# A change to a kernel

A Trainium2 kernel in Tile for eight cores. Each change is traced through the code before it is run; then its result is given, and at the end why.

## The inputs

From the reference program:

~~~python
kernel_name = 'mk_sandwich_d1_jaxref_r8_c86aa6'
~~~

The reference program's inputs, by name, type and shape, before any split over the cores:

~~~text
L0_attn_x: bfloat16 [32, 256, 128]
L0_attn_wqkv: bfloat16 [128, 384]
L0_attn_wo: bfloat16 [128, 128]
L0_ffn_router_w: bfloat16 [4, 128, 4]
L0_ffn_router_b: bfloat16 [4, 4]
L0_ffn_ln_g: bfloat16 [4, 4, 128]
L0_ffn_ln_b: bfloat16 [4, 4, 128]
L0_ffn_w1: bfloat16 [4, 4, 128, 512]
L0_ffn_b1: bfloat16 [4, 4, 512]
L0_ffn_w2: bfloat16 [4, 4, 512, 128]
L0_ffn_b2: bfloat16 [4, 4, 128]
~~~

## The kernel

This version passes the check below. Lines that stand in the diff are not repeated here, as marked.

~~~python
import numpy as np
import ml_dtypes
import concourse.bass as bass
import concourse.tile as tile
from concourse import mybir
F32 = mybir.dt.float32
BF16 = mybir.dt.bfloat16
OP = mybir.AluOpType
AF = mybir.ActivationFunctionType
AX = mybir.AxisListType.X
EPS = 1e-5
# ... lines 12 to 18 stand in the diff
    keep = np.arange(P)[None, :] >= m
    mask = keep.astype(np.float32)
# ... lines 21 to 48 stand in the diff
        thr = cp.tile([P, 16], F32, name="thr")
# ... lines 50 to 80 stand in the diff
            if l == 0:
                for t in range(4):
                    nc.sync.dma_start(
# ... lines 84 to 105 stand in the diff
        )
        wq_v = wqkv[:, 0:128].rearrange("p (g j d) -> p g j d", g=4, j=4)
        pq_v = pcw[:, 0:128].rearrange("p (g j d) -> p g j d", g=4, j=4)
        wqz_v = wqz[:].rearrange("p v (g j d) -> p v g j d", g=4, j=4)
        for j in range(4):
            nc.vector.scalar_tensor_tensor(
# ... lines 112 to 122 stand in the diff
            for t in range(n):
                nc.vector.bn_stats(st[:, t, :], src(t))
                nc.vector.bn_aggr(mv[:, t, :], st[:, t, :])
            return mv
        def rstd_of(mv, n, tagp):
            ve = sp.tile([P, n], F32, name="ve", tag="ve" + tagp)
            rstd = sp.tile([P, n], F32, name="rstd", tag="rs" + tagp)
# ... lines 130 to 159 stand in the diff
                        start=True, stop=True,
                    )
                dst = qz[:, :, 2 * jj : 2 * jj + 2, :].rearrange("p t j n -> p j t n")
                if jj == 0:
# ... lines 164 to 174 stand in the diff
                else:
                    nc.tensor.matmul(pv[:, 128:256], xT[:, t, :], wkv[:, 128:256], start=True, stop=True)
                nc.scalar.activation(
# ... lines 178 to 447 stand in the diff
~~~

## The check

Each version is built for the chip and then run in the instruction-level simulator with its race detector on. The run must end, and the outputs must be finite and agree with the reference within bounds. A version can fail by a data race, a semaphore race, a deadlock, NaN or inf, wrong values, a read of memory that it has not written, or a refusal by the build. The simulator fills memory that was never written with NaN and refuses most reads of bytes that still belong to an earlier tile. Tile gives a tile its slot at its first write; tiles of one tag take their slots in the order in which the code first writes them, while other ready work may be reordered; a deadlock over slots is found when the kernel is built.

## Change 1, to the kernel above

~~~diff
--- before.py
+++ after.py
@@ -12,7 +12,12 @@
 L, E, H, F = 4, 4, 128, 512
 P = 128
 def input_shard_spec():
-    return {"L0_attn_x": (("core_a", "core_b", "hbm"), None, None)}
+    c8 = ("core_a", "core_b", "hbm")
+    return {
+        "L0_attn_x": (c8, None, None),
+        "L0_ffn_w1": (None, None, None, c8),
+        "L0_ffn_b1": (None, None, c8),
+    }
 def _consts():
     ident = np.eye(P, dtype=np.float32)
     m = np.arange(P)[:, None]
@@ -21,28 +26,34 @@
     neg = np.where(keep, 0.0, -1e38).astype(np.float32)
     bd = (np.arange(16)[None, :] == (m // 8)).astype(np.float32)
     bd = np.repeat(bd, 9, axis=1)
-    cat = np.concatenate([ident, mask, neg, bd], axis=1)
+    cat = np.concatenate([mask, neg, bd], axis=1)
     thr = np.zeros((P, 16), np.float32)
     for e in range(4):
         for f in range(4):
             thr[:, e * 4 + f] = -1e-37 if f < e else 0.0
-    return cat.astype(ml_dtypes.bfloat16), thr
+    return ident.astype(ml_dtypes.bfloat16), cat.astype(ml_dtypes.bfloat16), thr
 def kernel(tc, ins, outs):
     nc = tc.nc
     x_in = ins["L0_attn_x"]
     out = outs[0]
-    cat_np, thr_np = _consts()
+    id_np, cat_np, thr_np = _consts()
     NC_ = cat_np.shape[1]
+    FS = F // 8
     with (
         tc.sbuf_pool(name="const", bufs=1) as cp,
         tc.sbuf_pool(name="work", bufs=2) as wp,
-        tc.sbuf_pool(name="small", bufs=4) as sp,
-        tc.psum_pool(name="ps", bufs=2) as pp,
+        tc.sbuf_pool(name="small", bufs=6) as sp,
+        tc.psum_pool(name="psb", bufs=2) as ppb,
+        tc.psum_pool(name="psm", bufs=4) as ppm,
     ):
+        def big(shape, name):
+            return ppb.tile(shape, F32, name=name, tag="big")
+        def one(shape, name, dt=F32):
+            return ppm.tile(shape, dt, name=name, tag="m")
         xnat = cp.tile([P, 8, H], BF16, name="xnat")
         xv = x_in.rearrange("b (t p) h -> p (b t) h", p=P)
-        xres = [cp.tile([P, 4, H], BF16, name=f"xres{a}") for a in range(2)]
-        xrv = x_in.rearrange("b n h -> (b n) h").rearrange("(a p s) h -> a p s h", a=2, s=4)
+        xres = cp.tile([P, 4, 2, H], BF16, name="xres")
+        ident = cp.tile([P, P], BF16, name="ident")
         cat = cp.tile([P, NC_], BF16, name="cat")
         wqkv = cp.tile([P, 3 * H], BF16, name="wqkv")
         wo = cp.tile([P, H], BF16, name="wo")
@@ -50,31 +61,40 @@
         rw = cp.tile([P, L, E], BF16, name="rw")
         rb = cp.tile([P, L * E], BF16, name="rb")
         gb = cp.tile([32, H], BF16, name="gb")
-        b1s = cp.tile([P, F], BF16, name="b1s")
+        b1bc = cp.tile([P, 16, FS], BF16, name="b1bc")
         b2p = cp.tile([P, L, 4, H], BF16, name="b2p")
-        w1r = [cp.tile([P, E, F], BF16, name=f"w1r{l}") for l in range(L)]
+        w1r = cp.tile([P, 16, FS], BF16, name="w1r")
         w2 = [cp.tile([P, E, 4, H], BF16, name=f"w2_{l}") for l in range(L)]
+        nc.scalar.dma_start(ident[:], nc.inline_tensor(id_np, name="id_c")[:, :])
         nc.sync.dma_start(xnat[:, 0:4, :], xv[:, 0:4, :])
         nc.scalar.dma_start(wqkv[:], ins["L0_attn_wqkv"][:, :])
-        nc.scalar.dma_start(cat[:], nc.inline_tensor(cat_np, name="cat_c")[:, :])
+        nc.sync.dma_start(cat[:], nc.inline_tensor(cat_np, name="cat_c")[:, :])
         nc.sync.dma_start(xnat[:, 4:8, :], xv[:, 4:8, :])
-        nc.gpsimd.memset(b1s[:], 0.0)
-        nc.vector.memset(b2p[:], 0.0)
-        nc.gpsimd.dma_start(gb[0:16, :], ins["L0_ffn_ln_g"].rearrange("l e h -> (l e) h"))
-        nc.gpsimd.dma_start(gb[16:32, :], ins["L0_ffn_ln_b"].rearrange("l e h -> (l e) h"))
-        nc.gpsimd.dma_start(b1s[0:16, :], ins["L0_ffn_b1"].rearrange("l e f -> (l e) f"))
-        nc.sync.dma_start(xres[0][:], xrv[0])
-        nc.sync.dma_start(w1r[0][:], ins["L0_ffn_w1"][0].rearrange("e h f -> h e f"))
-        nc.scalar.dma_start(wo[:], ins["L0_attn_wo"][:, :])
-        nc.gpsimd.dma_start(rw[:], ins["L0_ffn_router_w"].rearrange("l h e -> h l e"))
+        nc.sync.dma_start(gb[0:16, :], ins["L0_ffn_ln_g"].rearrange("l e h -> (l e) h"))
+        nc.sync.dma_start(gb[16:32, :], ins["L0_ffn_ln_b"].rearrange("l e h -> (l e) h"))
+        nc.sync.dma_start(w1r[:], ins["L0_ffn_w1"].rearrange("l e h f -> h (l e) f"))
+        nc.gpsimd.dma_start(
+            b1bc[:].rearrange("p a f -> p (a f)"),
+            ins["L0_ffn_b1"].rearrange("l e f -> (l e f)").partition_broadcast(P),
+        )
+        nc.sync.dma_start(wo[:], ins["L0_attn_wo"][:, :])
+        nc.sync.dma_start(xres[:], x_in.rearrange("b (p s) h -> p b s h", s=2))
+        nc.sync.dma_start(thr[:], nc.inline_tensor(thr_np, name="thr_c")[:, :])
+        nc.sync.dma_start(rw[:], ins["L0_ffn_router_w"].rearrange("l h e -> h l e"))
         nc.gpsimd.dma_start(
             rb[:], ins["L0_ffn_router_b"].rearrange("l e -> (l e)").partition_broadcast(P)
         )
-        nc.gpsimd.dma_start(thr[:], nc.inline_tensor(thr_np, name="thr_c")[:, :])
-        nc.sync.dma_start(xres[1][:], xrv[1])
+        ones = cp.tile([P, P], BF16, name="ones")
+        nc.vector.memset(ones[:], 1.0)
+        mhalf = cp.tile([P, 8], F32, name="mhalf")
+        nc.vector.memset(mhalf[:], -0.5)
+        wqz = cp.tile([P, 4, P], BF16, name="wqz")
+        nc.gpsimd.memset(wqz[:], 0.0)
+        nc.gpsimd.memset(b2p[:], 0.0)
+        cmbp = [cp.tile([P, P], BF16, name=f"cmbp{a}") for a in range(3)]
+        for a in range(3):
+            nc.gpsimd.memset(cmbp[a][:], 0.0)
         for l in range(L):
-            if l > 0:
-                nc.sync.dma_start(w1r[l][:], ins["L0_ffn_w1"][l].rearrange("e h f -> h e f"))
             nc.sync.dma_start(
                 w2[l][:], ins["L0_ffn_w2"][l].rearrange("e (p c) h -> p e c h", c=4)
             )
@@ -84,22 +104,11 @@
                         b2p[4 * t : 4 * t + 4, :, t, :],
                         ins["L0_ffn_b2"].rearrange("l e h -> e l h"),
                     )
-        ident = cat[:, 0:128]
-        cmask = cat[:, 128:256]
-        nmask = cat[:, 256:384]
-        bdm = cat[:, 384:528]
-        ones = cp.tile([P, P], BF16, name="ones")
-        nc.gpsimd.memset(ones[:], 1.0)
-        mhalf = cp.tile([P, 8], F32, name="mhalf")
-        nc.gpsimd.memset(mhalf[:], -0.5)
-        wqz = cp.tile([P, 4, P], BF16, name="wqz")
-        nc.gpsimd.memset(wqz[:], 0.0)
-        cmbp = [cp.tile([P, P], BF16, name=f"cmbp{a}") for a in range(2)]
-        for a in range(2):
-            nc.gpsimd.memset(cmbp[a][:], 0.0)
-        nc.gpsimd.tensor_scalar(b1s[0:16, :], b1s[0:16, :], 1.0 / 128.0, 0.0, OP.mult, OP.add)
+        cmask = cat[:, 0:128]
+        nmask = cat[:, 128:256]
+        bdm = cat[:, 256:400]
         wkv = cp.tile([P, 256], BF16, name="wkv")
-        pcw = pp.tile([P, 384], F32, name="pcw", tag="y")
+        pcw = one([P, 384], "pcw")
         nc.tensor.matmul(pcw[:], ones[:], wqkv[:], start=True, stop=True)
         nc.vector.scalar_tensor_tensor(
             wkv[:], pcw[:, 128:384], -1.0 / 128.0, wqkv[:, 128:384], OP.mult, OP.add
@@ -112,11 +121,6 @@
                 wqz_v[:, j, :, j, :], pq_v[:, :, j, :], -1.0 / 128.0, wq_v[:, :, j, :],
                 OP.mult, OP.add,
             )
-        woc = cp.tile([P, H], BF16, name="woc")
-        wos = cp.tile([P, 1], F32, name="wos")
-        nc.vector.tensor_reduce(wos[:], wo[:], AX, OP.add)
-        nc.vector.tensor_scalar(wos[:], wos[:], -1.0 / 128.0, None, OP.mult)
-        nc.vector.tensor_scalar(woc[:], wo[:], wos[:], None, OP.add)
         def bn(src, n, tagp):
             st = sp.tile([P, n, 6], F32, name="st", tag="st" + tagp)
             mv = sp.tile([P, n, 2], F32, name="mv", tag="mv" + tagp)
@@ -130,30 +134,34 @@
             nc.gpsimd.tensor_scalar(ve[:], mv[:, :, 1], 1.0, EPS, OP.mult, OP.add)
             nc.gpsimd.tensor_tensor(rstd[:], ve[:], mhalf[:, 0:n], OP.pow)
             return ve, rstd
-        x1 = [cp.tile([P, 4, H], F32, name=f"x1_{a}") for a in range(2)]
-        X = [cp.tile([P, 4, H], F32, name=f"X{a}") for a in range(2)]
-        first = {}
-        def attn(a):
-            hs = slice(4 * a, 4 * a + 4)
+        x1 = cp.tile([P, 8, H], F32, name="x1")
+        X = cp.tile([P, 8, H], F32, name="X")
+        f_mup = cp.tile([P, 8], F32, name="f_mup")
+        f_r = cp.tile([P, 8], F32, name="f_r")
+        f_std = cp.tile([P, 8], F32, name="f_std")
+        f_nstd = cp.tile([P, 8], F32, name="f_nstd")
+        woc = cp.tile([P, H], BF16, name="woc")
+        def prep_wo():
+            wos = cp.tile([P, 1], F32, name="wos")
+            nc.vector.tensor_reduce(wos[:], wo[:], AX, OP.add)
+            nc.vector.tensor_scalar(wos[:], wos[:], -1.0 / 128.0, None, OP.mult)
+            nc.vector.tensor_scalar(woc[:], wo[:], wos[:], None, OP.add)
+        def prep(a):
             xT = wp.tile([P, 4, P], BF16, name="xT")
-            tp = pp.tile([P, 4, P], BF16, name="tp", tag="misc")
+            tp = one([P, 4, P], "tp", BF16)
             for t in range(4):
-                nc.tensor.transpose(tp[:, t, :], xnat[:, 4 * a + t, :], ident)
+                nc.tensor.transpose(tp[:, t, :], xnat[:, 4 * a + t, :], ident[:])
             nc.scalar.activation(xT[:], tp[:], AF.Copy)
             mv = bn(lambda t: xnat[:, 4 * a + t, :], 4, "a")
             ve, r = rstd_of(mv, 4, "a")
-            r2 = sp.tile([P, 4], F32, name="r2")
-            nc.vector.reciprocal(r2[:], ve[:])
-            se = sp.tile([P, 4], F32, name="se")
-            nc.vector.scalar_tensor_tensor(se[:], ve[:], EPS, r[:], OP.mult, OP.mult)
             xs = xT[:].rearrange("p t n -> p (t n)")
             kT = wp.tile([P, 4, P], BF16, name="kT")
             qz = wp.tile([P, 4, 4, P], BF16, name="qz")
-            pk = pp.tile([P, 4, P], F32, name="pk", tag="misc")
+            pk = one([P, 4, P], "pk")
             nc.tensor.matmul(pk[:].rearrange("p t n -> p (t n)"), wkv[:, 0:128], xs, start=True, stop=True)
             nc.scalar.activation(kT[:], pk[:], AF.Relu)
             for jj in range(2):
-                pq = pp.tile([P, 2, 4, P], F32, name="pq", tag="big")
+                pq = big([P, 2, 4, P], "pq")
                 for j2 in range(2):
                     nc.tensor.matmul(
                         pq[:, j2].rearrange("p t n -> p (t n)"), wqz[:, 2 * jj + j2, :], xs,
@@ -164,11 +172,15 @@
                     nc.scalar.activation(dst, pq[:], AF.Relu)
                 else:
                     nc.vector.tensor_scalar(dst, pq[:], 0.0, None, OP.max)
+            r2 = sp.tile([P, 4], F32, name="r2")
+            nc.vector.reciprocal(r2[:], ve[:])
+            se = sp.tile([P, 4], F32, name="se")
+            nc.vector.scalar_tensor_tensor(se[:], ve[:], EPS, r[:], OP.mult, OP.mult)
             v1 = wp.tile([P, 4, 16, 9], BF16, name="v1")
             ktok = wp.tile([P, 2, P], BF16, name="ktok")
             nc.gpsimd.tensor_copy(v1[:, :, :, 8], r[:].unsqueeze(2).to_broadcast([P, 4, 16]))
             for t in range(4):
-                pv = pp.tile([P, 256], F32, name="pv", tag="y")
+                pv = one([P, 256], "pv")
                 if t % 2 == 0:
                     nc.tensor.matmul(pv[:], xT[:, t, :], wkv[:], start=True, stop=True)
                     nc.scalar.activation(ktok[:, t // 2, :], pv[:, 0:128], AF.Relu)
@@ -178,270 +190,297 @@
                     v1[:, t, :, 0:8], pv[:, 128:256].rearrange("p (h d) -> p h d", d=8),
                     AF.Copy, scale=r2[:, t : t + 1],
                 )
-            kv = wp.tile([P, 2, 144], BF16, name="kv")
-            pkv = pp.tile([P, 2, 144], F32, name="pkv", tag="y")
-            for b in range(2):
-                nc.tensor.matmul(
-                    pkv[:, b, :], ktok[:, b, :], v1[:, 2 * b].rearrange("p h e -> p (h e)"),
-                    start=True, stop=True,
-                )
-            nc.vector.tensor_tensor(kv[:], pkv[:], bdm.unsqueeze(1).to_broadcast([P, 2, 144]), OP.mult)
-            yT_ps = pp.tile([P, 4, P], BF16, name="yTp", tag="misc")
-            yn = wp.tile([P, 4, H], BF16, name="yn")
-            for b in range(2):
-                py = pp.tile([P, 2, 16, 9], F32, name="py", tag="y")
-                for i in range(2):
-                    t = 2 * b + i
-                    sT = wp.tile([P, 4, 4, P], BF16, name="sT")
-                    psd = pp.tile([P, 2, 512], F32, name="psd", tag="big")
-                    psa = pp.tile([P, 2, 512], F32, name="psa", tag="big")
-                    for g in range(2, 4):
+            return kT, qz, v1, ktok, se
+        def batch(a, b, pr):
+            kT, qz, v1, ktok, se = pr
+            kv = wp.tile([P, 144], BF16, name="kv")
+            py = None
+            yn = wp.tile([P, 2, H], BF16, name="yn")
+            for i in range(2):
+                t = 2 * b + i
+                sT = wp.tile([P, 4, 4, P], BF16, name="sT", bufs=3)
+                psa = big([P, 2, 512], "psa")
+                psd = big([P, 2, 512], "psd")
+                for g in range(2, 4):
+                    nc.tensor.matmul(
+                        psa[:, g - 2, :].rearrange("p (j n) -> p j n", n=P), ident[:],
+                        nmask.unsqueeze(1).to_broadcast([P, 4, P]),
+                        start=True, stop=False, skip_group_check=True,
+                    )
+                for g in range(4):
+                    ps = psd if g < 2 else psa
+                    nc.tensor.matmul(
+                        ps[:, g % 2, :], kT[32 * g : 32 * g + 32, t, :],
+                        qz[32 * g : 32 * g + 32, t].rearrange("p j n -> p (j n)"),
+                        start=(g < 2), stop=True, tile_position=(32 * g, 0),
+                        skip_group_check=True,
+                    )
+                nc.vector.tensor_tensor(
+                    sT[:, 0:2].rearrange("p g j n -> p (g j) n"),
+                    psd[:].rearrange("p g (j n) -> p (g j) n", n=P),
+                    cmask.unsqueeze(1).to_broadcast([P, 8, P]),
+                    OP.mult,
+                )
+                nc.scalar.activation(
+                    sT[:, 2:4].rearrange("p g j n -> p g (j n)"), psa[:], AF.Relu
+                )
+                if i == 0:
+                    pkv = one([P, 144], "pkv")
+                    nc.tensor.matmul(
+                        pkv[:], ktok[:, b, :], v1[:, 2 * b].rearrange("p h e -> p (h e)"),
+                        start=True, stop=True,
+                    )
+                    nc.vector.tensor_tensor(kv[:], pkv[:], bdm, OP.mult)
+                    py = one([P, 2, 16, 9], "py")
+                if i == 1:
+                    for j in range(4):
                         nc.tensor.matmul(
-                            psa[:, g - 2, :].rearrange("p (j n) -> p j n", n=P), ident,
-                            nmask.unsqueeze(1).to_broadcast([P, 4, P]),
-                            start=True, stop=False, skip_group_check=True,
+                            py[:, i].rearrange("p h e -> p (h e)"), qz[:, t, j, :], kv[:],
+                            start=(j == 0), stop=False, skip_group_check=True,
                         )
-                    for g in range(4):
-                        ps = psd if g < 2 else psa
-                        nc.tensor.matmul(
-                            ps[:, g % 2, :], kT[32 * g : 32 * g + 32, t, :],
-                            qz[32 * g : 32 * g + 32, t].rearrange("p j n -> p (j n)"),
-                            start=(g < 2), stop=True, tile_position=(32 * g, 0),
-                            skip_group_check=True,
-                        )
-                    nc.vector.tensor_tensor(
-                        sT[:, 0:2].rearrange("p g j n -> p (g j) n"),
-                        psd[:].rearrange("p g (j n) -> p (g j) n", n=P),
-                        cmask.unsqueeze(1).to_broadcast([P, 8, P]),
-                        OP.mult,
-                    )
-                    nc.scalar.activation(
-                        sT[:, 2:4].rearrange("p g j n -> p g (j n)"), psa[:], AF.Relu
-                    )
-                    if i == 1:
-                        for j in range(4):
-                            nc.tensor.matmul(
-                                py[:, i].rearrange("p h e -> p (h e)"), qz[:, t, j, :], kv[:, b, :],
-                                start=(j == 0), stop=False, skip_group_check=True,
-                            )
-                    for hh in range(16):
-                        nc.tensor.matmul(
-                            py[:, i, hh, :], sT[:, hh // 4, hh % 4, :], v1[:, t, hh, :],
-                            start=(i == 0), stop=True, skip_group_check=True,
-                        )
-                den = sp.tile([P, 2, 16], F32, name="den")
-                nc.vector.tensor_tensor(
-                    den[:], py[:, :, :, 8],
-                    se[:, 2 * b : 2 * b + 2].unsqueeze(2).to_broadcast([P, 2, 16]), OP.add,
-                )
-                nc.vector.reciprocal(den[:], den[:])
-                nc.vector.tensor_tensor(
-                    yn[:, 2 * b : 2 * b + 2, :].rearrange("p t (h d) -> p (t h) d", d=8),
-                    py[:].rearrange("p t h e -> p (t h) e")[:, :, 0:8],
-                    den[:].rearrange("p t h -> p (t h)").unsqueeze(2).to_broadcast([P, 32, 8]),
-                    OP.mult,
-                )
-                for i in range(2):
-                    nc.tensor.transpose(yT_ps[:, 2 * b + i, :], yn[:, 2 * b + i, :], ident)
-            yT = wp.tile([P, 512], BF16, name="yT")
-            nc.scalar.activation(yT[:], yT_ps[:].rearrange("p t n -> p (t n)"), AF.Copy)
-            yTs = yT[:].rearrange("p (n s) -> p s n", s=4)
-            po = pp.tile([P, 4, H], F32, name="po", tag="misc")
-            for s in range(4):
+                for hh in range(16):
+                    nc.tensor.matmul(
+                        py[:, i, hh, :], sT[:, hh // 4, hh % 4, :], v1[:, t, hh, :],
+                        start=(i == 0), stop=True, skip_group_check=True,
+                    )
+            den = sp.tile([P, 2, 16], F32, name="den")
+            nc.vector.tensor_tensor(
+                den[:], py[:, :, :, 8],
+                se[:, 2 * b : 2 * b + 2].unsqueeze(2).to_broadcast([P, 2, 16]), OP.add,
+            )
+            nc.vector.reciprocal(den[:], den[:])
+            nc.vector.tensor_tensor(
+                yn[:].rearrange("p t (h d) -> p (t h) d", d=8),
+                py[:].rearrange("p t h e -> p (t h) e")[:, :, 0:8],
+                den[:].rearrange("p t h -> p (t h)").unsqueeze(2).to_broadcast([P, 32, 8]),
+                OP.mult,
+            )
+            tp2 = one([P, 2, P], "yTp", BF16)
+            for i in range(2):
+                nc.tensor.transpose(tp2[:, i, :], yn[:, i, :], ident[:])
+            yT = wp.tile([P, 256], BF16, name="yT")
+            nc.scalar.activation(yT[:], tp2[:].rearrange("p t n -> p (t n)"), AF.Copy)
+            yTs = yT[:].rearrange("p (n s) -> p s n", s=2)
+            po = one([P, 2, H], "po")
+            for s in range(2):
                 nc.tensor.matmul(po[:, s, :], yTs[:, s, :], woc[:], start=True, stop=True)
-            mv = bn(lambda t: po[:, t, :], 4, "o")
-            ve, r = rstd_of(mv, 4, "o")
-            for s in range(4):
+            bb = 2 * a + b
+            sl = slice(2 * bb, 2 * bb + 2)
+            mv = bn(lambda t: po[:, t, :], 2, "o")
+            ve, r = rstd_of(mv, 2, "o")
+            for s in range(2):
                 nc.vector.scalar_tensor_tensor(
-                    x1[a][:, s, :], po[:, s, :], r[:, s : s + 1], xres[a][:, s, :],
+                    x1[:, 2 * bb + s, :], po[:, s, :], r[:, s : s + 1], xres[:, bb, s, :],
                     OP.mult, OP.add,
                 )
-            mv = bn(lambda t: x1[a][:, t, :], 4, "x")
-            ve = sp.tile([P, 2, 4], F32, name="ve2")
-            rr = sp.tile([P, 2, 4], F32, name="rr2")
+            mv = bn(lambda t: x1[:, 2 * bb + t, :], 2, "x")
+            ve = sp.tile([P, 2, 2], F32, name="ve2")
+            rr = sp.tile([P, 2, 2], F32, name="rr2")
             nc.gpsimd.tensor_scalar(ve[:, 0], mv[:, :, 1], 1.0 + EPS, EPS * EPS, OP.mult, OP.add)
             nc.gpsimd.tensor_scalar(ve[:, 1], mv[:, :, 1], 1.0, EPS, OP.mult, OP.add)
             nc.gpsimd.tensor_tensor(
                 rr[:].rearrange("p a b -> p (a b)"), ve[:].rearrange("p a b -> p (a b)"),
-                mhalf[:], OP.pow,
-            )
-            sq = sp.tile([P, 4], F32, name="sq")
+                mhalf[:, 0:4], OP.pow,
+            )
+            nc.gpsimd.tensor_copy(f_r[:, sl], rr[:, 0])
+            sq = sp.tile([P, 2], F32, name="sq")
             nc.gpsimd.tensor_tensor(sq[:], ve[:, 0], rr[:, 0], OP.mult)
-            mup = sp.tile([P, 4], F32, name="mup0")
-            nc.gpsimd.tensor_tensor(mup[:], mv[:, :, 0], sq[:], OP.subtract)
-            std = sp.tile([P, 4], F32, name="std0")
-            nc.gpsimd.tensor_tensor(std[:], sq[:], rr[:, 1], OP.mult)
-            mup0 = sp.tile([P, 4], F32, name="mup00")
-            nc.gpsimd.tensor_scalar(mup0[:], std[:], -1.0, 0.0, OP.mult, OP.add)
-            nmr = sp.tile([P, 4], F32, name="nmr")
+            nc.gpsimd.tensor_tensor(f_mup[:, sl], mv[:, :, 0], sq[:], OP.subtract)
+            nc.gpsimd.tensor_tensor(f_std[:, sl], sq[:], rr[:, 1], OP.mult)
+            nc.gpsimd.tensor_scalar(f_nstd[:, sl], f_std[:, sl], -1.0, 0.0, OP.mult, OP.add)
+            nmr = sp.tile([P, 2], F32, name="nmr")
             nc.gpsimd.tensor_tensor(nmr[:], mv[:, :, 0], rr[:, 1], OP.mult)
             nc.gpsimd.tensor_scalar(nmr[:], nmr[:], -1.0, 0.0, OP.mult, OP.add)
-            for s in range(4):
+            for s in range(2):
                 nc.gpsimd.tensor_scalar(
-                    X[a][:, s, :], x1[a][:, s, :], rr[:, 1, s : s + 1], nmr[:, s : s + 1],
+                    X[:, 2 * bb + s, :], x1[:, 2 * bb + s, :], rr[:, 1, s : s + 1], nmr[:, s : s + 1],
                     OP.mult, OP.add,
                 )
-            first[a] = (x1[a], mup, rr[:, 0], std, mup0)
-        w1f = [cp.tile([P, E, 4, P], BF16, name=f"w1f{l}") for l in range(L)]
+        w1m = cp.tile([P, 16, 4, 16], BF16, name="w1m")
+        w1a = cp.tile([P, 8, 16, 4, 16], BF16, name="w1a")
         gT = cp.tile([P, 16], F32, name="gT")
         bT = cp.tile([P, 16], F32, name="bT")
         cs = cp.tile([P, 16], F32, name="cs")
-        def fold_prep():
-            pgb = pp.tile([P, 32], BF16, name="pgb", tag="y")
+        def fold(cc, sem):
+            pgb = one([P, 32], "pgb", BF16)
             nc.tensor.transpose(pgb[:], gb[:], ident[0:32, 0:32])
             nc.vector.tensor_copy(gT[:], pgb[:, 0:16])
             nc.vector.tensor_tensor(bT[:], pgb[:, 16:32], gT[:], OP.subtract)
             nc.vector.tensor_scalar(bT[:], bT[:], 1.0 / 128.0, None, OP.mult)
-            pcs = pp.tile([P, 16], F32, name="pcs", tag="y")
+            for h in range(2):
+                pf = one([P, 8, FS], "pf")
+                for k in range(8):
+                    le = 8 * h + k
+                    Cm = wp.tile([P, P], BF16, name="Cm", bufs=3)
+                    nc.gpsimd.tensor_scalar(
+                        Cm[:], ident[:], gT[:, le : le + 1], bT[:, le : le + 1], OP.mult, OP.add
+                    )
+                    nc.tensor.matmul(pf[:, k, :], Cm[:], w1r[:, le, :], start=True, stop=True)
+                for c in range(4):
+                    nc.vector.scalar_tensor_tensor(
+                        w1m[:, 8 * h : 8 * h + 8, c, :],
+                        b1bc[:, 8 * h : 8 * h + 8].rearrange("p l (i c) -> p l i c", c=4)[:, :, :, c],
+                        1.0 / 128.0,
+                        pf[:].rearrange("p l (i c) -> p l i c", c=4)[:, :, :, c],
+                        OP.mult, OP.add,
+                    )
+            inc = cc.remote_dma_broadcast_einops(
+                w1a[:].rearrange("p r l c i -> p r (l c i)"),
+                w1m[:].rearrange("p l c i -> p (l c i)"), remote_sem=sem,
+                repeat="R p f -> S p R f",
+            )
+            cc.wait_inc(sem, inc, acquire=[w1a[:]])
+        def router_prep():
+            pcs = one([P, 16], "pcs")
             nc.tensor.matmul(pcs[:], ones[:], rw[:].rearrange("p l e -> p (l e)"), start=True, stop=True)
             nc.vector.tensor_copy(cs[:], pcs[:])
-        def fold(l):
-            for e in range(E):
-                le = l * E + e
-                Cm = wp.tile([P, P], BF16, name="Cm")
-                nc.gpsimd.tensor_scalar(
-                    Cm[:], ident, gT[:, le : le + 1], bT[:, le : le + 1], OP.mult, OP.add
-                )
-                pf = pp.tile([P, F], F32, name="pf", tag="misc")
-                nc.tensor.matmul(
-                    pf[:], ident[:, le : le + 1].to_broadcast([P, P]), b1s[:], start=True, stop=False
-                )
-                nc.tensor.matmul(pf[:], Cm[:], w1r[l][:, e, :], start=False, stop=True)
-                nc.any.tensor_copy(w1f[l][:, e], pf[:].rearrange("p (q c) -> p c q", c=4))
-        def step(a, l):
-            xh = X[a]
+        def step(t0, n, l, cmb):
+            src = x1 if l == 0 else X
+            ts = slice(t0, t0 + n)
             if l == 0:
-                src, mup, rstd, std, mup_l = first[a]
+                mup, rstd, std, mup_l = f_mup[:, ts], f_r[:, ts], f_std[:, ts], f_nstd[:, ts]
             else:
-                src = xh
-                mv = bn(lambda t: xh[:, t, :], 4, "m")
-                ve, r = rstd_of(mv, 4, "m")
+                mv = bn(lambda t: X[:, t0 + t, :], n, "m")
+                ve, r = rstd_of(mv, n, "m")
                 rstd = r[:]
-                std = sp.tile([P, 4], F32, name="std")
-                nc.gpsimd.tensor_tensor(std[:], ve[:], rstd, OP.mult)
-                mup = sp.tile([P, 4], F32, name="mup")
-                nc.gpsimd.tensor_tensor(mup[:], mv[:, :, 0], std[:], OP.subtract)
-                mup_l = mup
-            u = wp.tile([P, 4, H], BF16, name="u")
-            tp = pp.tile([P, 4, P], BF16, name="tpu", tag="misc")
-            for t in range(4):
+                std_t = sp.tile([P, n], F32, name="std")
+                nc.gpsimd.tensor_tensor(std_t[:], ve[:], rstd, OP.mult)
+                mup_t = sp.tile([P, n], F32, name="mup")
+                nc.gpsimd.tensor_tensor(mup_t[:], mv[:, :, 0], std_t[:], OP.subtract)
+                std = std_t[:]
+                mup = mup_l = mup_t[:]
+            u = wp.tile([P, n, H], BF16, name="u")
+            tp = one([P, n, P], "tpu", BF16)
+            for t in range(n):
                 nc.vector.tensor_scalar(
-                    u[:, t, :], src[:, t, :], mup[:, t : t + 1], rstd[:, t : t + 1],
+                    u[:, t, :], src[:, t0 + t, :], mup[:, t : t + 1], rstd[:, t : t + 1],
                     OP.subtract, OP.mult,
                 )
-                nc.tensor.transpose(tp[:, t, :], u[:, t, :], ident)
-            uT = wp.tile([P, 4, P], BF16, name="uT")
-            nc.scalar.activation(uT[:], tp[:], AF.Copy)
+                nc.tensor.transpose(tp[:, t, :], u[:, t, :], ident[:])
+            uT = wp.tile([P, n, P], BF16, name="uT")
+            nc.vector.tensor_copy(uT[:], tp[:])
             us = uT[:].rearrange("p t n -> p (t n)")
-            plg = pp.tile([P, 4, E], F32, name="plg", tag="misc")
-            for t in range(4):
+            plg = one([P, n, E], "plg")
+            for t in range(n):
                 nc.tensor.matmul(plg[:, t, :], uT[:, t, :], rw[:, l, :], start=True, stop=True)
-            lb = sp.tile([P, 4, E], F32, name="lb")
+            lb = sp.tile([P, n, E], F32, name="lb")
             nc.gpsimd.tensor_tensor(
-                lb[:], mup_l[:].unsqueeze(2).to_broadcast([P, 4, E]),
-                cs[:, 4 * l : 4 * l + 4].unsqueeze(1).to_broadcast([P, 4, E]), OP.mult,
+                lb[:], mup_l.unsqueeze(2).to_broadcast([P, n, E]),
+                cs[:, 4 * l : 4 * l + 4].unsqueeze(1).to_broadcast([P, n, E]), OP.mult,
             )
             nc.gpsimd.tensor_tensor(
-                lb[:], lb[:], rb[:, 4 * l : 4 * l + 4].unsqueeze(1).to_broadcast([P, 4, E]), OP.add
-            )
-            lg = sp.tile([P, 4, E], F32, name="lg")
-            nc.vector.tensor_tensor(
-                lg[:], plg[:], std[:].unsqueeze(2).to_broadcast([P, 4, E]), OP.mult
+                lb[:], lb[:], rb[:, 4 * l : 4 * l + 4].unsqueeze(1).to_broadcast([P, n, E]), OP.add
+            )
+            lg = sp.tile([P, n, E], F32, name="lg")
+            nc.vector.tensor_tensor(
+                lg[:], plg[:], std.unsqueeze(2).to_broadcast([P, n, E]), OP.mult
             )
             nc.vector.tensor_tensor(lg[:], lg[:], lb[:], OP.add)
-            D = sp.tile([P, 4, E, E], F32, name="D")
-            nc.vector.tensor_tensor(
-                D[:], lg[:].unsqueeze(2).to_broadcast([P, 4, E, E]),
-                lg[:].unsqueeze(3).to_broadcast([P, 4, E, E]), OP.subtract,
+            D = sp.tile([P, n, E, E], F32, name="D")
+            nc.vector.tensor_tensor(
+                D[:], lg[:].unsqueeze(2).to_broadcast([P, n, E, E]),
+                lg[:].unsqueeze(3).to_broadcast([P, n, E, E]), OP.subtract,
             )
             nc.vector.tensor_tensor(
                 D[:], D[:],
-                thr[:].rearrange("p (e f) -> p e f", f=E).unsqueeze(1).to_broadcast([P, 4, E, E]),
+                thr[:].rearrange("p (e f) -> p e f", f=E).unsqueeze(1).to_broadcast([P, n, E, E]),
                 OP.is_gt,
             )
-            rank = sp.tile([P, 4, E], F32, name="rank")
+            rank = sp.tile([P, n, E], F32, name="rank")
             nc.vector.tensor_reduce(rank[:], D[:], AX, OP.add)
-            msk = sp.tile([P, 4, E], F32, name="msk")
+            msk = sp.tile([P, n, E], F32, name="msk")
             nc.vector.tensor_scalar(msk[:], rank[:], 1.5, 0.5, OP.is_lt, OP.mult)
-            ml = sp.tile([P, 4, E], F32, name="ml")
+            ml = sp.tile([P, n, E], F32, name="ml")
             nc.vector.tensor_tensor(ml[:], msk[:], lg[:], OP.mult)
-            sm = sp.tile([P, 4], F32, name="sm")
+            sm = sp.tile([P, n], F32, name="sm")
             nc.vector.tensor_reduce(sm[:], ml[:], AX, OP.add)
             nc.vector.tensor_tensor(
-                ml[:], lg[:], sm[:].unsqueeze(2).to_broadcast([P, 4, E]), OP.subtract
-            )
-            th = sp.tile([P, 4, E], F32, name="th")
+                ml[:], lg[:], sm[:].unsqueeze(2).to_broadcast([P, n, E]), OP.subtract
+            )
+            th = sp.tile([P, n, E], F32, name="th")
             nc.scalar.activation(th[:], ml[:], AF.Tanh)
-            comb = sp.tile([P, 4, E], F32, name="comb")
+            comb = sp.tile([P, n, E], F32, name="comb")
             nc.vector.scalar_tensor_tensor(comb[:], th[:], 1.0, msk[:], OP.add, OP.mult)
-            nc.gpsimd.tensor_copy(cmbp[a][:, 0:16], comb[:].rearrange("p t e -> p (t e)"))
+            nc.gpsimd.tensor_copy(cmb[:, 0 : 4 * n], comb[:].rearrange("p t e -> p (t e)"))
             def bias2():
-                pct = pp.tile([P, P], BF16, name="pct", tag="misc")
-                nc.tensor.transpose(pct[:], cmbp[a][:], ident)
+                pct = one([P, P], "pct", BF16)
+                nc.tensor.transpose(pct[:], cmb[:], ident[:])
                 combT = sp.tile([P, P], BF16, name="combT")
                 nc.scalar.activation(combT[:], pct[:], AF.Copy)
-                pb2 = pp.tile([P, 4, H], F32, name="pb2", tag="misc")
-                for t in range(4):
+                pb2 = one([P, n, H], "pb2")
+                for t in range(n):
                     nc.tensor.matmul(pb2[:, t, :], combT[:], b2p[:, l, t, :], start=True, stop=True)
-                sb2 = wp.tile([P, 4, H], F32, name="sb2")
+                sb2 = wp.tile([P, n, H], F32, name="sb2")
                 nc.scalar.activation(sb2[:], pb2[:], AF.Copy)
-                for t in range(4):
-                    nc.gpsimd.tensor_tensor(xh[:, t, :], xh[:, t, :], sb2[:, t, :], OP.add)
+                for t in range(n):
+                    nc.gpsimd.tensor_tensor(X[:, t0 + t, :], X[:, t0 + t, :], sb2[:, t, :], OP.add)
+            nt = n * P
             for e in range(E):
-                hT = wp.tile([P, 4, 512], BF16, name="hT")
-                for cc in range(2):
-                    ph = pp.tile([P, 2, 512], F32, name="ph", tag="big")
-                    for c2 in range(2):
+                hT = wp.tile([P, 4, nt], BF16, name="hT")
+                cpt = 1024 // nt
+                for c0 in range(0, 4, cpt):
+                    ph = big([P, cpt, nt], "ph")
+                    for c2 in range(cpt):
                         nc.tensor.matmul(
-                            ph[:, c2, :], w1f[l][:, e, 2 * cc + c2, :], us, start=True, stop=True
+                            ph[:, c2, :], w1a[:, :, 4 * l + e, c0 + c2, :], us,
+                            start=True, stop=True,
                         )
-                    nc.scalar.activation(hT[:, 2 * cc : 2 * cc + 2, :], ph[:], AF.Gelu)
-                py = pp.tile([P, 4, H], F32, name="pyy", tag="y")
-                for t in range(4):
+                    nc.scalar.activation(hT[:, c0 : c0 + cpt, :], ph[:], AF.Gelu)
+                py = one([P, n, H], "pyy")
+                for t in range(n):
                     for c in range(4):
                         nc.tensor.matmul(
                             py[:, t, :], hT[:, c, t * P : (t + 1) * P], w2[l][:, e, c, :],
                             start=(c == 0), stop=(c == 3),
                         )
-                for t in range(4):
+                for t in range(n):
                     nc.vector.scalar_tensor_tensor(
-                        xh[:, t, :], py[:, t, :], comb[:, t, e : e + 1], xh[:, t, :],
+                        X[:, t0 + t, :], py[:, t, :], comb[:, t, e : e + 1], X[:, t0 + t, :],
                         OP.mult, OP.add,
                     )
                 if e == 1:
                     bias2()
-        mine = [cp.tile([P, 4, H], BF16, name=f"mine{a}") for a in range(2)]
-        every = [cp.tile([P, 8, 4 * H], BF16, name=f"every{a}") for a in range(2)]
-        def final(a, cc, sem):
-            xh = X[a]
-            mv = bn(lambda t: xh[:, t, :], 4, "f")
-            ve, r = rstd_of(mv, 4, "f")
-            for t in range(4):
+        mine = [cp.tile([P, 2, H], BF16, name=f"mine{b}") for b in range(4)]
+        every = [cp.tile([P, 8, 2 * H], BF16, name=f"every{b}") for b in range(4)]
+        ov = out.rearrange("(r b) (p s) h -> b p r (s h)", r=8, s=2)
+        def final(b, cc, sem):
+            mv = bn(lambda t: X[:, 2 * b + t, :], 2, "f")
+            ve, r = rstd_of(mv, 2, "f")
+            for t in range(2):
                 nc.vector.tensor_scalar(
-                    xh[:, t, :], xh[:, t, :], mv[:, t, 0:1], r[:, t : t + 1],
+                    X[:, 2 * b + t, :], X[:, 2 * b + t, :], mv[:, t, 0:1], r[:, t : t + 1],
                     OP.subtract, OP.mult,
                 )
-                nc.gpsimd.tensor_tensor(mine[a][:, t, :], xh[:, t, :], x1[a][:, t, :], OP.add)
+                nc.gpsimd.tensor_tensor(mine[b][:, t, :], X[:, 2 * b + t, :], x1[:, 2 * b + t, :], OP.add)
             inc = cc.remote_dma_broadcast_einops(
-                every[a][:], mine[a][:].rearrange("p t h -> p (t h)"), remote_sem=sem,
+                every[b][:], mine[b][:].rearrange("p t h -> p (t h)"), remote_sem=sem,
                 repeat="R p f -> S p R f",
             )
-            cc.wait_inc(sem, inc, acquire=[every[a][:]])
-            ov = out.rearrange("b n h -> (b n) h").rearrange("(r a p s) h -> a p r (s h)", r=8, a=2, s=4)
+            cc.wait_inc(sem, inc, acquire=[every[b][:]])
             for q in range(2):
                 eng = nc.sync if q == 0 else nc.scalar
-                eng.dma_start(ov[a][:, 4 * q : 4 * q + 4], every[a][:, 4 * q : 4 * q + 4])
-        fold_prep()
-        attn(0)
-        fold(0)
-        attn(1)
+                eng.dma_start(ov[b][:, 4 * q : 4 * q + 4], every[b][:, 4 * q : 4 * q + 4])
         with tc.collective(
-            replica_groups=[list(range(8))], shared_outs=[every[0][:], every[1][:]], sems=2
+            replica_groups=[list(range(8))],
+            shared_outs=[w1a[:]] + [ev[:] for ev in every], sems=5,
         ) as cc:
+            pr0 = prep(0)
+            fold(cc, cc.sems[4])
+            batch(0, 0, pr0)
+            pr1 = prep(1)
+            prep_wo()
+            batch(0, 1, pr0)
+            batch(1, 0, pr1)
+            batch(1, 1, pr1)
+            router_prep()
             for l in range(L):
-                for a in range(2):
-                    step(a, l)
-                    if a == 0 and l + 1 < L:
-                        fold(l + 1)
-            for a in range(2):
-                final(a, cc, cc.sems[a])
+                step(0, 4, l, cmbp[0])
+                if l == L - 1:
+                    final(0, cc, cc.sems[0])
+                    final(1, cc, cc.sems[1])
+                    step(4, 2, l, cmbp[1])
+                    final(2, cc, cc.sems[2])
+                    step(6, 2, l, cmbp[2])
+                    final(3, cc, cc.sems[3])
+                else:
+                    step(4, 4, l, cmbp[1])
~~~

### Trace

1. Hunks in order.
 - Specs: `L0_ffn_w1` and `L0_ffn_b1` are now sharded over F, so FS = 64. `_consts` splits `ident` off `cat`.
 - Pools: `psb` has 2 slots of tag "big" and `psm` has 4 slots of tag "m". `small` goes to 6.
 - Loads: `xres` is one tile with s=2, and `b1bc`, a small `w1r` and three `cmbp` appear. `gb`, `rw` and `thr` move to the sync queue.
 - Views: `cmask`, `nmask` and `bdm` shift down by 128 columns.
 - `woc` and `wos` move from straight-line code into `prep_wo()`.
 - `attn` becomes `prep(a)` and `batch(a, b, pr)`. `x1` and `X` become [P, 8, H] tiles, and `f_mup`, `f_r`, `f_std`, `f_nstd` carry the first-layer statistics.
 - `fold` covers all 16 experts' shards once and broadcasts `w1m` into `w1a` with semaphore `cc.sems[4]`.
 - `router_prep` now writes `cs`. `step` takes t0 and n, `final` works per batch, and the call sequence sits inside the collective with sems=5.

2. PSUM. `big([P, 2, 512])` is 4096 bytes per partition, two banks, and two slots take 4 banks. The largest "m" tile is 2048 bytes, for instance `pf` at 8*64*4 or `pk` at 4*128*4. Four slots take 4 banks. The total is 8, the number of banks that the Trainium skill's PSUM page gives, so it fits exactly. For n=2, `cpt = 1024 // 256 = 4` and `ph` is 4*256*4 = 4096 bytes, also within its slot.

3. Constants. `cat` is mask 128, neg 128 and bd 16*9 = 144, 400 columns in all. The views 0:128, 128:256 and 256:400 match. `ident` has its own DMA ahead of its uses.

4. Token layout. The local x is four batches of 256 tokens. In `batch`, `yT` holds tokens i*128+n, and `"p (n s) -> p s n"` with s=2 puts token 2p+s on partition p of `po[:, s, :]`. `xres` loads `"b (p s) h -> p b s h"`, the same token. The first call gives bb=0 and writes x1 tiles 0:2; `batch(1, 0, pr1)` gives bb=2 and tiles 4:6; the last gives bb=3 and tiles 6:8. `ov` uses `"(r b) (p s) h -> b p r (s h)"`, which agrees.

5. Does the w1 fold keep the F order that w2 needs? `w2` pairs f = 4p+c. In the shard of rank r, f = 64r + 4i + c, hence p = 16r + i. `w1m[..., c, :]` takes `[:, :, :, c]` of `(i c)`, and `w1a[:, :, 4 * l + e, c0 + c2, :]` enumerates (r, i), giving 128 columns in the order p. The bias was b1/128 added to every row, and the new operand supplies `1.0 / 128.0` times `b1bc`. Its first input is SBUF and its second is PSUM, so only one tensor input is from PSUM. The arithmetic is preserved. The stationary operand has two free dims, [8, 16]; whether the builder takes it is not shown.

6. Order of `prep_wo`. The question is who writes `woc` before its first read. The only writer is in
 `nc.vector.tensor_scalar(woc[:], wo[:], wos[:], None, OP.add)`,
 and that line stands inside `def prep_wo():`. A definition emits nothing; the instruction is traced at the call.
 The calls run: `pr0 = prep(0)`, `fold(cc, cc.sems[4])`, `batch(0, 0, pr0)`, `pr1 = prep(1)`, `prep_wo()`, `batch(0, 1, pr0)`, and so on.
 `prep` uses ident, wkv and wqz. `fold` uses gb, ident, w1r and b1bc. Neither calls `prep_wo`.

7. First trip, `batch(0, 0, pr0)`: at its end stands
 `nc.tensor.matmul(po[:, s, :], yTs[:, s, :], woc[:], start=True, stop=True)`
 for s=0 and s=1. At that point no instruction has written `woc`. The line `woc = cp.tile([P, H], BF16, name="woc")` is symbolic, and there is no memset of it. Dependencies follow traced order, so the later write is a write after this read and cannot supply it. The matmul takes its 128 columns of moving data from bytes that nobody wrote.
 The middle trip, `batch(0, 1, pr0)`, and the last, `batch(1, 1, pr1)`, come after `prep_wo()` and are sound. Only batch 0 of each core is hit, but it is hit on every schedule.

8. Could the left-out lines write `woc`? The diff adds the tile itself after `f_nstd`, and every use after that stands in printed hunks. The old early writes are removed lines. Nothing closes the suspicion.

9. Other places. `cs` is written by `router_prep()` before the first `step`. `gT` and `bT` are written in `fold` before `Cm`. `cmbp[1]` keeps columns 8:16 of layer 2 when `step(4, 2, l, cmbp[1])` writes only 0:8, but `b2p[:, l, t, :]` is zero outside rows 4t to 4t+3, so those finite rows add 0. `b2p` is memset before its DMAs.

10. PSUM flags in `py`: for i=0 each head starts and stops its own 9 columns. For i=1 the j=0 matmul starts over 144 columns and the heads add with start=False. The start of i=1 clears bits, not data, so i=0's finished columns stay. The traced order on one bank of one tensor is kept as queue order.

11. Semaphores: five `sems` serve `sems[0]` to `sems[3]` in `final` and `sems[4]` in `fold`, one transfer each. Each core sends before it waits, so no cycle appears. The slots of `kT`, `qz`, `v1` and `ktok` are two each, for `pr0` and `pr1`.

12. Weighing. The certain fault is the read of `woc` by the first batch before `prep_wo()` has been traced. Its bytes are unwritten, so the run should stop at that read; if it were let through, NaN would spread through `po` to `x1`. A builder objection to reading a tile without a slot is a lesser possibility, as are the legality of the [8, 16] stationary operand and of the DMAs moved to sync. The forecast is a read of memory never written.

Verdict before the run: it reads memory that it has not written, or goes out of bounds (chance of passing: 3 in 100).

### Result

The version was refused by the build.

~~~text
AssertionError: matmul: the stationary operand (lhsT) lowers to [[8192, 128], [1024, 8], [1, 16]], which must be a [K, M] pattern with exactly one free dimension (got 3 dims including the partition dim); slice or rearrange lhsT so its free dims merge (the compiler back end: "RHS AP can only have one free dimension")
~~~

## Trying a fix

The message rejects the `lhsT` of the `ph` matmul in `step`. `w1a` is [P, 8, 16, 4, 16], so fixing expert and c leaves ranks 16*4*16 = 1024 elements apart and 16 adjacent values: [1024, 8], [1, 16]. 8192 is the partition row. These two free dims cannot merge. The change set this off by gathering shards rank by rank; the old `w1f[l][:, e, c, :]` had 128 adjacent columns. A repair can put the rank just outside i. A local reorder after the broadcast does so and leaves the printed transfer alone; a permuted remote destination is untested here. No other printed stationary operand has two unmergeable free dims. Separately, steps 6 and 7 hold: `woc` is read before `prep_wo()`, so that call moves ahead of the first batch.

~~~diff
--- before.py
+++ after.py
@@ -299,4 +299,5 @@
         w1m = cp.tile([P, 16, 4, 16], BF16, name="w1m")
         w1a = cp.tile([P, 8, 16, 4, 16], BF16, name="w1a")
+        w1f = cp.tile([P, 64, 8, 16], BF16, name="w1f")
         gT = cp.tile([P, 16], F32, name="gT")
         bT = cp.tile([P, 16], F32, name="bT")
@@ -335,4 +336,9 @@
             nc.tensor.matmul(pcs[:], ones[:], rw[:].rearrange("p l e -> p (l e)"), start=True, stop=True)
             nc.vector.tensor_copy(cs[:], pcs[:])
+            for l in range(L):
+                nc.vector.tensor_copy(
+                    w1f[:, 16 * l : 16 * l + 16].rearrange("p m r i -> p r m i"),
+                    w1a[:, :, 4 * l : 4 * l + 4].rearrange("p r l c i -> p r (l c) i"),
+                )
         def step(t0, n, l, cmb):
             src = x1 if l == 0 else X
@@ -423,5 +429,6 @@
                     for c2 in range(cpt):
                         nc.tensor.matmul(
-                            ph[:, c2, :], w1a[:, :, 4 * l + e, c0 + c2, :], us,
+                            ph[:, c2, :],
+                            w1f[:, 16 * l + 4 * e + c0 + c2].rearrange("p r i -> p (r i)"), us,
                             start=True, stop=True,
                         )
@@ -467,7 +474,7 @@
             pr0 = prep(0)
             fold(cc, cc.sems[4])
+            prep_wo()
             batch(0, 0, pr0)
             pr1 = prep(1)
-            prep_wo()
             batch(0, 1, pr0)
             batch(1, 0, pr1)
~~~

Each stationary operand becomes 128 adjacent elements in the order 16r+i, which `w2` expects. The copies follow `wait_inc` and read `w1a`, so they wait for its count, and no send depends on them. `w1f` adds 16 KiB per partition, which the printed tiles leave room for. `woc` now has its writer first. What remains is the build's view of the broadcast and of the whole schedule, which the first refusal may have hidden. Chance of passing: 77 in 100.

The patched version passed the check.

The run confirms that the patched version builds and passes; it was not run on a chip. The patch cures the refused operand and keeps F sharding, at the cost of four copies and 16 KiB per partition. No run tested the `prep_wo()` move alone. "No send depends on them" is false: the broadcasts in `final` follow `step`, which reads `w1f`. The earlier read was `w1f[l][:, e, 2 * cc + c2, :]`, not `w1f[l][:, e, c, :]`.

## Why change 1 failed

Without `perf_mode=DoubleRow`, as here, a stationary operand may have one free dimension after merging; the rule comes from the build's own message, which quotes the compiler back end. Here the outer dimension would merge with the inner one only if its step equalled the inner step times the inner count, 1·16 = 16. Before the change `w1f` was a local tile `[P, E, 4, P]`, with the 128 columns of one expert and c side by side, so the operand had one free dimension and kept the rule.

On a chip. The build refuses this version, so no program exists and nothing reaches a chip.

The trace in hindsight. Step 5 stood at the fault. It wrote that "The stationary operand has two free dims, [8, 16]" and left acceptance as "not shown"; step 12 then ranked it a lesser possibility. The strides were never computed, although the tile's shape alone gives them.

Step 12 expected the run to stop at the `woc` read, and that forecast was the false step. No run took place: the build stopped at the `w1a` matmul, although the `woc` matmul is traced earlier.

The `woc` finding of step 7 itself holds in the code: `batch(0, 0, pr0)` is traced before `prep_wo()`, and nothing else writes `woc`. How that read would be reported was not run, since the patched version mends both places at once.

To carry over. When a gathered or sharded layout becomes a matmul's stationary operand, write out its [step, count] pairs and check that all free dims merge into one; weigh such a build refusal ahead of faults that only a run can show.
